# A change to a kernel

A Trainium2 kernel in Tile for eight cores. Each change is traced through the code before it is run; then its result is given, and at the end why.

## The reference

~~~python
import numpy as np
import jax
import jax.numpy as jnp
def _softmax(x, axis=-1):
    return jax.nn.softmax(x, axis=axis)
def _gelu(x):
    return jax.nn.gelu(x, approximate=True)
def _silu(x):
    return jax.nn.silu(x)
def _sigmoid(x):
    return jax.nn.sigmoid(x)
def _layernorm(x, axis=-1, eps=1e-05):
    m = jnp.mean(x, axis=axis, keepdims=True)
    v = jnp.var(x, axis=axis, keepdims=True)
    return (x - m) / jnp.sqrt(v + eps)
def _scatter_add(tgt, idx, src, axis=0):
    return tgt.at[idx].add(src)
def _segment_sum(src, seg, n):
    return jax.ops.segment_sum(src, seg, n)
kernel_name = 'mk_adaln_d1_jaxref_r4_e0b12a'
def setup_float32(seed: int=0):
    np.random.seed(seed)
    _w = jnp.asarray
    def _L0_attn_setup():
        import jax, jax.numpy as jnp
        import numpy as np
        key = jax.random.key(0)
        k1, k2, k3 = jax.random.split(key, 3)
        N, S, D = (8, 512, 256)
        x = jax.random.normal(k1, (N, S, D), dtype=jnp.float32)
        std = np.sqrt(2.0 / D).astype(np.float32)
        w_lhs = jax.random.normal(k2, (1, 1, D), dtype=jnp.float32) * std
        w_rhs = jax.random.normal(k3, (1, 1, D), dtype=jnp.float32) * std
        return {'x': x, 'w_lhs': w_lhs, 'w_rhs': w_rhs}
    _L0_attn_in = _L0_attn_setup()
    def _L0_ffn_setup():
        import jax, jax.numpy as jnp
        import numpy as np
        HIDDEN = 256
        INTER = 1024
        key = jax.random.key(0)
        k1, k2, k3, k4, k5 = jax.random.split(key, 5)
        hidden_states = jax.random.normal(k1, (4, 512, HIDDEN), dtype=jnp.float32)
        W1 = jax.random.normal(k2, (HIDDEN, INTER), dtype=jnp.float32) * (1.0 / np.sqrt(HIDDEN))
        b1 = jax.random.normal(k3, (INTER,), dtype=jnp.float32) * 0.02
        W2 = jax.random.normal(k4, (INTER, HIDDEN), dtype=jnp.float32) * (1.0 / np.sqrt(INTER))
        b2 = jax.random.normal(k5, (HIDDEN,), dtype=jnp.float32) * 0.02
        return {'hidden_states': hidden_states, 'W1': W1, 'b1': b1, 'W2': W2, 'b2': b2}
    _L0_ffn_in = _L0_ffn_setup()
    _L0_c = _w((lambda *s: np.random.randn(*s).astype(np.float32) * 0.05)(8, 256))
    _L0_wmod = _w((lambda *s: np.random.randn(*s).astype(np.float32) * 0.05)(256, 6 * 256) * 256 ** (-0.5))
    _d = {'L0_attn_x': _L0_attn_in['x'], 'L0_attn_w_lhs': _L0_attn_in['w_lhs'], 'L0_attn_w_rhs': _L0_attn_in['w_rhs'], 'L0_ffn_W1': _L0_ffn_in['W1'], 'L0_ffn_b1': _L0_ffn_in['b1'], 'L0_ffn_W2': _L0_ffn_in['W2'], 'L0_ffn_b2': _L0_ffn_in['b2'], 'L0_c': _L0_c, 'L0_wmod': _L0_wmod}
    _x0 = _d['L0_attn_x']
    _d['L0_attn_x'] = jax.random.normal(jax.random.fold_in(jax.random.key(0), 1), (8, 1024, 256), dtype=_x0.dtype)
    del _x0
    return _d
def reference_float32(L0_attn_x, L0_attn_w_lhs, L0_attn_w_rhs, L0_ffn_W1, L0_ffn_b1, L0_ffn_W2, L0_ffn_b2, L0_c, L0_wmod):
    def _L0_attn_ref(x, w_lhs, w_rhs):
        import jax, jax.numpy as jnp
        import numpy as np
        lhs = x * w_lhs
        rhs = x * w_rhs
        scores = jnp.einsum('nsd,ntd->nst', lhs, rhs)
        attn = jax.nn.softmax(scores, axis=2)
        return jnp.einsum('nst,ntd->nsd', attn, x)
    def _L0_ffn_ref(hidden_states, W1, b1, W2, b2):
        import jax, jax.numpy as jnp
        import numpy as np
        HIDDEN = 256
        INTER = 1024
        h = jax.nn.relu(jnp.einsum('bsh,hi->bsi', hidden_states, W1) + b1)
        return jnp.einsum('bsi,ih->bsh', h, W2) + b2
    x = L0_attn_x
    mod = (_silu(L0_c) @ L0_wmod).reshape(L0_c.shape[0], 6, 1, -1)
    sa, ca, ga, sb, cb, gb = (mod[:, 0], mod[:, 1], mod[:, 2], mod[:, 3], mod[:, 4], mod[:, 5])
    ga = (2 * (ga >= 0) - 1) * jnp.maximum(jnp.abs(ga), 0.25)
    gb = (2 * (gb >= 0) - 1) * jnp.maximum(jnp.abs(gb), 0.25)
    h = _layernorm(x, axis=-1) * (1 + ca) + sa
    x = x + ga * _L0_attn_ref(h, L0_attn_w_lhs, L0_attn_w_rhs)
    h = _layernorm(x, axis=-1) * (1 + cb) + sb
    x = x + gb * _L0_ffn_ref(h, L0_ffn_W1, L0_ffn_b1, L0_ffn_W2, L0_ffn_b2)
    return x
_drawn_inputs = setup_float32
def setup_float32(seed=0):
    import zlib
    import numpy as np
    out = dict(_drawn_inputs(seed))
    spreads = {}
    factors = {'L0_attn_w_lhs': 8.0, 'L0_attn_w_rhs': 8.0, 'L0_ffn_b1': 8.0, 'L0_ffn_b2': 8.0}
    for name, (base, spread) in spreads.items():
        noise = np.random.default_rng([zlib.crc32(name.encode()), seed]).standard_normal(out[name].shape)
        drawn = base * np.exp(spread * noise) if base else spread * noise
        out[name] = jnp.asarray(drawn.astype(out[name].dtype))
    for name, factor in factors.items():
        out[name] = (out[name] * factor).astype(out[name].dtype)
    return out
def setup_inputs():
    return {k: jnp.asarray(v).astype(jnp.bfloat16) for k, v in setup_float32(0).items()}
def reference(**inputs):
    out = reference_float32(**{k: v.astype(jnp.float32) for k, v in inputs.items()})
    return jax.tree.map(lambda v: v.astype(jnp.bfloat16), out)
~~~

## The kernel

This version passes the check below.

~~~python
from concourse import bass, mybir
from concourse.libnrt import PhysicalAddress, logical_to_physical_core_id, get_dma_mask_from_physical
from concourse.masks import make_identity
ET = mybir.EngineType
ALU = mybir.AluOpType
ACT = mybir.ActivationFunctionType
AX = mybir.AxisListType
BF = mybir.dt.bfloat16
F32 = mybir.dt.float32
def input_shard_spec():
    return {"L0_attn_x": (("core_a", "core_b", "hbm"), None, None),
            "L0_c": (("core_a", "core_b", "hbm"), None)}
def gather_to_rank0(tc, cc, srcs, slots, ov):
    nc = tc.nc
    for arm in tc.SwitchCoreId(engines=[ET.Pool, ET.SP], n=256):
        base = arm.logical - arm.logical % 8
        r = arm.logical % 8
        node = arm.pa.node_id
        root = PhysicalAddress.from_phys(logical_to_physical_core_id(base, node), node)
        if r == 0:
            cc.wait_entry_barrier(synchronizes=[])
            total = 0
            for q in range(1, 8):
                total += bin(get_dma_mask_from_physical(logical_to_physical_core_id(base + q, node), root.phys)).count("1")
            for j in range(len(srcs)):
                if j < len(srcs) - 1:
                    nc.sync.dma_start(out=ov[:, 0, j, :], in_=srcs[j][:])
                if j == len(srcs) - 2:
                    nc.sync.dma_start(out=ov[:, 0, j + 1, :], in_=srcs[j + 1][:])
                cc.wait_inc(cc.sems[j], total, acquire=[slots[j][:]])
                nc.sync.dma_start(out=ov[:, 1:8, j, :], in_=slots[j][:, 1:8, :])
        else:
            mask = get_dma_mask_from_physical(arm.pa.phys, root.phys)
            for j in range(len(srcs)):
                cc.remote_dma(slots[j][:, r, :], srcs[j][:], remote_sem=cc.sems[j],
                              pid=root.pnc, routing_id=root.rid, dma_engine_mask=mask)
def kernel(tc, ins, outs):
    nc = tc.nc
    x, out = ins["L0_attn_x"], outs[0]
    NB = 8
    TOP, SHIFT, VSCALE = 84.0, 78.0, 2.0 ** -10
    ov = out[:, :, :].rearrange("r (p j) d -> p r j d", j=NB)
    xv = x[0, :, :].rearrange("(p j) d -> p j d", j=NB)
    with tc.sbuf_pool(name="const", bufs=1) as cp, \
            tc.sbuf_pool(name="work", bufs=2) as wp, \
            tc.psum_pool(name="psV", bufs=2) as psV, \
            tc.psum_pool(name="psT", bufs=2) as psT:
        psS_scope = tc.psum_pool(name="psS", bufs=2)
        psS = psS_scope.__enter__()
        slots = [cp.tile([128, 8, 256], BF, name=f"ev{j}") for j in range(NB)]
        res = [cp.tile([128, 256], BF, name=f"res{j}") for j in range(NB)]
        with tc.collective(replica_groups=[list(range(8))], shared_outs=[e[:] for e in slots], sems=NB) as cc:
            with tc.manual_schedule(engines={ET.PE, ET.Activation, ET.DVE, ET.Pool, ET.SP}):
                cT = cp.tile([128, 2], BF, name="cT")
                wlr = cp.tile([128, 2, 2], BF, name="wlr")
                nc.scalar.dma_start(out=cT[:], in_=ins["L0_c"][0, :].rearrange("(k p) -> p k", p=128))
                nc.scalar.preload_act_table_set("natural_log_exp_and_others")
                xa = cp.tile([128, 8, 256], BF, name="xa")
                wm = [cp.tile([128, 2, 512], BF, name=f"wm{h}") for h in range(3)]
                wmv = ins["L0_wmod"][:, :].rearrange("(k p) n -> p k n", p=128)
                w1 = cp.tile([128, 2, 1024], BF, name="w1")
                w2 = cp.tile([128, 8, 256], BF, name="w2")
                b1 = cp.tile([128, 8], BF, name="b1")
                b2 = cp.tile([128, 2], BF, name="b2")
                nc.sync.dma_start(out=xa[:, 0:2, :], in_=xv[:, 0:2, :])
                nc.sync.dma_start(out=xa[:, 2:4, :], in_=xv[:, 2:4, :])
                nc.sync.dma_start(out=wlr[:, 0, :], in_=ins["L0_attn_w_lhs"][0, 0, :].rearrange("(k p) -> p k", p=128))
                nc.sync.dma_start(out=wlr[:, 1, :], in_=ins["L0_attn_w_rhs"][0, 0, :].rearrange("(k p) -> p k", p=128))
                nc.sync.dma_start(out=wm[0][:], in_=wmv[:, :, 0:512])
                nc.sync.dma_start(out=wm[1][:], in_=wmv[:, :, 512:1024])
                nc.sync.dma_start(out=wm[2][:], in_=wmv[:, :, 1024:1536])
                nc.sync.dma_start(out=xa[:, 4:8, :], in_=xv[:, 4:8, :])
                nc.sync.dma_start(out=b2[:], in_=ins["L0_ffn_b2"][:].rearrange("(k p) -> p k", p=128))
                nc.sync.dma_start(out=w2[:], in_=ins["L0_ffn_W2"][:, :].rearrange("(k p) n -> p k n", p=128))
                nc.sync.dma_start(out=w1[:], in_=ins["L0_ffn_W1"][:, :].rearrange("(k p) n -> p k n", p=128))
                nc.sync.dma_start(out=b1[:], in_=ins["L0_ffn_b1"][:].rearrange("(k p) -> p k", p=128))
                zero = cp.tile([128, 512], BF, name="zero")
                nc.vector.memset(zero[:], 0.0)
                ident = cp.tile([128, 128], BF, name="ident")
                make_identity(nc, ident[:])
                eps = cp.tile([128, 1], F32, name="eps")
                nc.vector.memset(eps[:], 1e-5)
                one = cp.tile([128, 1], F32, name="one")
                nc.vector.memset(one[:], 1.0)
                ones = cp.tile([128, 128], BF, name="ones")
                nc.gpsimd.memset(ones[:], 1.0)
                vv = cp.tile([128, NB, 257], BF, name="vv")
                nc.gpsimd.memset(vv[:, :, 256:257], VSCALE)
                pw = psS.tile([128, 2, 512], F32, name="pw", tag="a")
                for n in range(11):
                    nc.tensor.matmul(pw[:, 0, :], lhsT=zero[:, 0:128], rhs=zero[:], start=True, stop=True)
                st = cp.tile([128, 8, 6], F32, name="st")
                mv = cp.tile([128, 8, 2], F32, name="mv")
                rs = cp.tile([128, 8], F32, name="rs")
                xn = [cp.tile([128, 256], BF, name=f"xn{i}") for i in range(NB)]
                def stats(*blocks):
                    for i in blocks:
                        nc.vector.bn_stats(out=st[:, i, :], in_=xa[:, i, :])
                    for i in blocks:
                        nc.vector.bn_aggr(out=mv[:, i, :], in_=st[:, i, :])
                def normalise(i):
                    nc.vector.tensor_scalar(out=xn[i][:], in0=xa[:, i, :], scalar1=mv[:, i, 0:1],
                                            scalar2=rs[:, i:i + 1], op0=ALU.subtract, op1=ALU.mult)
                def rstd(a, b):
                    nc.scalar.activation(out=rs[:, a:b], in_=mv[:, a:b, 1], func=ACT.Ln, bias=eps[:])
                    nc.scalar.activation(out=rs[:, a:b], in_=rs[:, a:b], func=ACT.Exp, scale=-0.5)
                u = cp.tile([128, 2], F32, name="u")
                ua = cp.tile([128, 2], F32, name="ua")
                sgn = cp.tile([128, 2], F32, name="sgn")
                th = cp.tile([128, 2], F32, name="th")
                sc = cp.tile([128, 2], BF, name="sc")
                nc.gpsimd.tensor_scalar(out=th[:], in0=cT[:], scalar1=-80.0, scalar2=None, op0=ALU.max)
                nc.scalar.activation(out=th[:], in_=th[:], func=ACT.Exp, scale=-1.0)
                nc.scalar.activation(out=th[:], in_=th[:], func=ACT.Ln, bias=one[:])
                nc.scalar.activation(out=th[:], in_=th[:], func=ACT.Exp, scale=-1.0)
                nc.gpsimd.tensor_tensor(out=u[:], in0=wlr[:, 0, :], in1=wlr[:, 1, :], op=ALU.mult)
                nc.gpsimd.tensor_scalar(out=sgn[:], in0=u[:], scalar1=0.0, scalar2=2.0, op0=ALU.is_ge, op1=ALU.mult)
                nc.gpsimd.tensor_tensor(out=sc[:], in0=th[:], in1=cT[:], op=ALU.mult)
                nc.gpsimd.tensor_scalar(out=sgn[:], in0=sgn[:], scalar1=1.0, scalar2=None, op0=ALU.subtract)
                nc.gpsimd.tensor_tensor(out=ua[:], in0=u[:], in1=sgn[:], op=ALU.mult)
                nc.gpsimd.tensor_scalar(out=ua[:], in0=ua[:], scalar1=1e-37, scalar2=None, op0=ALU.max)
                mod = cp.tile([128, 6, 2], F32, name="mod")
                def columns(name, *parts):
                    pm = psV.tile([128, 4 * len(parts)], F32, name=name, tag="v")
                    for q, h in enumerate(parts):
                        for col in range(4):
                            c = 4 * q + col
                            for k in range(2):
                                nc.tensor.matmul(pm[:, c:c + 1], lhsT=wm[h][:, k, col * 128:(col + 1) * 128],
                                                 rhs=sc[:, k:k + 1], start=(k == 0), stop=(k == 1))
                    return pm
                stats(0, 1)
                rstd(0, 2)
                stats(2, 3)
                rstd(2, 4)
                nc.scalar.activation(out=ua[:], in_=ua[:], func=ACT.Ln)
                nc.scalar.activation(out=ua[:], in_=ua[:], func=ACT.Exp, scale=0.5)
                pm = columns("pm0", 0)
                normalise(0)
                normalise(1)
                normalise(2)
                normalise(3)
                ab = cp.tile([128, 2, 2], F32, name="ab")
                nc.vector.tensor_tensor(out=ab[:, 0, :], in0=pm[:, 0:2], in1=ua[:], op=ALU.mult)
                nc.vector.scalar_tensor_tensor(out=ab[:, 1, :], in0=pm[:, 2:4], scalar=1.0, in1=ua[:], op0=ALU.add, op1=ALU.mult)
                nc.vector.tensor_copy(out=mod[:, 0:2, :].rearrange("p a b -> p (a b)"), in_=pm[:])
                aT = [cp.tile([128, 2, 512], BF, name=f"aT{h}") for h in range(2)]
                bT = cp.tile([128, 2, 1024], BF, name="bT")
                sq = [cp.tile([128, 2, 512], BF, name=f"sq{h}") for h in range(2)]
                nb = [cp.tile([128, 1], F32, name=f"nb{h}") for h in range(2)]
                def transposes(h):
                    pts = [psT.tile([128, 512], BF, name=f"ptx{h}{k}", tag="t") for k in range(2)]
                    for j in range(4):
                        for k in range(2):
                            nc.tensor.transpose(pts[k][:, j * 128:(j + 1) * 128], xn[h * 4 + j][:, k * 128:(k + 1) * 128], ident[:])
                    return pts
                def fill_a(h, k, pts, engine):
                    if engine == "A":
                        nc.scalar.activation(out=aT[h][:, k, :], in_=pts[k][:], func=ACT.Identity, bias=ab[:, 0, k:k + 1], scale=ab[:, 1, k:k + 1])
                    else:
                        nc.vector.tensor_scalar(out=aT[h][:, k, :], in0=pts[k][:], scalar1=ab[:, 1, k:k + 1], scalar2=ab[:, 0, k:k + 1],
                                                op0=ALU.mult, op1=ALU.add)
                def fill_b(h, k):
                    nc.vector.tensor_scalar(out=bT[:, k, h * 512:(h + 1) * 512], in0=aT[h][:, k, :], scalar1=sgn[:, k:k + 1], scalar2=None, op0=ALU.mult)
                def norms(h):
                    pn = psV.tile([128, 512], F32, name=f"pn{h}", tag="v")
                    for k in range(2):
                        nc.tensor.matmul(pn[:], lhsT=ones[:], rhs=sq[h][:, k, :], start=(k == 0), stop=(k == 1))
                    return pn
                def largest(h, pn):
                    nc.vector.tensor_reduce(out=nb[h][:], in_=pn[:], axis=AX.X, op=ALU.max, negate=True)
                P = cp.tile([128, NB, 1024], BF, name="P")
                def pair_scores(i, n):
                    ps = psS.tile([128, 2, 512], F32, name=f"S{i}{n}", tag="a")
                    for k in (1, 0):
                        for q in range(2):
                            nc.tensor.matmul(ps[:, q, :], lhsT=bT[:, k, (i + q) * 128:(i + q + 1) * 128], rhs=aT[n][:, k, :],
                                             start=(k == 1), stop=(k == 0))
                    return ps
                def pair_exponent(i, n, ps, shift):
                    nc.scalar.activation(out=P[:, i:i + 2, n * 512:(n + 1) * 512], in_=ps[:], func=ACT.Exp, bias=shift[:], scale=1.0)
                pts = transposes(0)
                pm = columns("pm12", 1, 2)
                fill_a(0, 0, pts, "A")
                fill_a(0, 1, pts, "D")
                fill_b(0, 1)
                fill_b(0, 0)
                nc.gpsimd.tensor_tensor(out=sq[0][:, 1, :], in0=aT[0][:, 1, :], in1=aT[0][:, 1, :], op=ALU.mult)
                nc.scalar.activation(out=sq[0][:, 0, :], in_=aT[0][:, 0, :], func=ACT.Square)
                s00 = pair_scores(0, 0)
                junk = cp.tile([128, 256], F32, name="junk")
                nm7 = cp.tile([128, 1], F32, name="nm7")
                nc.scalar.activation(out=junk[:], in_=xa[:, 7, :], func=ACT.Copy, scale=-1.0 / 4096, accum_out=nm7[:])
                nc.scalar.activation(out=junk[:], in_=xa[:, 7, :], func=ACT.Square, scale=1.0 / 16, bias=nm7[:], accum_out=mv[:, 7, 1:2])
                stats(4, 5, 6)
                nc.vector.tensor_copy(out=mod[:, 2:6, :].rearrange("p a b -> p (a b)"), in_=pm[:])
                pn = norms(0)
                s20 = pair_scores(2, 0)
                nc.gpsimd.tensor_scalar(out=mv[:, 7, 0:1], in0=nm7[:], scalar1=-16.0, scalar2=None, op0=ALU.mult)
                rstd(4, 8)
                largest(0, pn)
                nC0 = cp.tile([128, 1], F32, name="nC0")
                for i in range(4, 8):
                    normalise(i)
                gt = cp.tile([128, 2, 2], F32, name="gt")
                sg_ = cp.tile([128, 2, 2], F32, name="sg_")
                g_ = mod[:, 2:6:3, :]
                nc.gpsimd.tensor_scalar(out=sg_[:], in0=g_, scalar1=0.0, scalar2=2.0, op0=ALU.is_ge, op1=ALU.mult)
                nc.gpsimd.tensor_scalar(out=sg_[:], in0=sg_[:], scalar1=1.0, scalar2=None, op0=ALU.subtract)
                nc.gpsimd.tensor_tensor(out=gt[:], in0=sg_[:], in1=g_, op=ALU.mult)
                nc.gpsimd.tensor_scalar(out=gt[:], in0=gt[:], scalar1=0.25, scalar2=None, op0=ALU.max)
                nc.gpsimd.tensor_scalar(out=nC0[:], in0=nb[0][:], scalar1=TOP, scalar2=-SHIFT, op0=ALU.add, op1=ALU.min)
                pair_exponent(0, 0, s00, nC0)
                nc.gpsimd.tensor_scalar(out=mod[:, 1:5:3, :], in0=mod[:, 1:5:3, :], scalar1=1.0, scalar2=None, op0=ALU.add)
                nc.gpsimd.tensor_tensor(out=gt[:], in0=gt[:], in1=sg_[:], op=ALU.mult)
                cols = cp.tile([128, 4, 2], BF, name="cols")
                g1 = cp.tile([128, 2], F32, name="g1")
                nc.gpsimd.tensor_tensor(out=g1[:], in0=mod[:, 1, :], in1=gt[:, 0, :], op=ALU.mult)
                nc.gpsimd.tensor_tensor(out=cols[:, 1, :], in0=mod[:, 0, :], in1=gt[:, 0, :], op=ALU.mult)
                nc.gpsimd.tensor_scalar(out=cols[:, 0, :], in0=g1[:], scalar1=VSCALE, scalar2=None, op0=ALU.mult)
                nc.gpsimd.tensor_copy(out=cols[:, 2, :], in_=gt[:, 1, :])
                nc.gpsimd.tensor_tensor(out=cols[:, 3, :], in0=b2[:], in1=gt[:, 1, :], op=ALU.mult)
                sp = [cp.tile([128, 2, 256], BF, name=f"sp{h}") for h in range(2)]
                def spread(h):
                    pg = psV.tile([128, 2, 2, 128], F32, name=f"pg{h}", tag="v")
                    for v in range(2):
                        for k in range(2):
                            nc.tensor.matmul(pg[:, v, k, :], lhsT=cols[:, 2 * h + v, k:k + 1].to_broadcast([128, 128]), rhs=ident[:], start=True, stop=True)
                    return pg
                def keep(h, pg):
                    nc.scalar.activation(out=sp[h][:].rearrange("p a b -> p (a b)"), in_=pg[:].rearrange("p a b c -> p (a b c)"), func=ACT.Copy)
                def values(*blocks):
                    for i in blocks:
                        nc.vector.tensor_tensor(out=vv[:, i, 0:256], in0=xn[i][:], in1=sp[0][:, 0, :], op=ALU.mult)
                pts = transposes(1)
                pg0 = spread(0)
                pg1 = spread(1)
                fill_a(1, 0, pts, "A")
                fill_a(1, 1, pts, "D")
                keep(0, pg0)
                for k in (1, 0):
                    nc.vector.tensor_tensor(out=sq[1][:, k, :], in0=aT[1][:, k, :], in1=aT[1][:, k, :], op=ALU.mult)
                pair_exponent(2, 0, s20, nC0)
                s01 = pair_scores(0, 1)
                pn = norms(1)
                s21 = pair_scores(2, 1)
                values(0, 1, 2)
                largest(1, pn)
                nC1 = cp.tile([128, 1], F32, name="nC1")
                okC = cp.tile([128, 1], F32, name="okC")
                nc.vector.tensor_scalar(out=nC1[:], in0=nb[1][:], scalar1=TOP, scalar2=nC0[:], op0=ALU.add, op1=ALU.min)
                keep(1, pg1)
                pair_exponent(0, 1, s01, nC1)
                pair_exponent(2, 1, s21, nC1)
                values(3)
                fill_b(1, 1)
                fill_b(1, 0)
                nc.vector.tensor_tensor(out=okC[:], in0=nC1[:], in1=nC0[:], op=ALU.is_equal)
                xg = cp.tile([128, NB * 256], F32, name="xg")
                def row256(t, i):
                    return t[:, i * 256:(i + 1) * 256]
                for i in range(NB):
                    nc.gpsimd.tensor_tensor(out=row256(xg, i), in0=xa[:, i, :], in1=sp[0][:, 1, :], op=ALU.add)
                values(4, 5, 6, 7)
                w2g = cp.tile([128, 8, 256], BF, name="w2g")
                for k in range(8):
                    nc.vector.tensor_tensor(out=w2g[:, k, :], in0=w2[:, k, :], in1=sp[1][:, 0, :], op=ALU.mult)
                po = [None] * NB
                def attend(i, pool, tag, part=range(8)):
                    if part[0] == 0:
                        po[i] = pool.tile([128, 257], F32, name=f"po{i}", tag=tag)
                    for t in part:
                        nc.tensor.matmul(po[i][:], lhsT=P[:, t, i * 128:(i + 1) * 128], rhs=vv[:, t, :], start=(t == 0), stop=(t == 7))
                def mirrored(t):
                    pm_ = psV.tile([128, 2, 512], BF, name=f"mr{t}", tag="v")
                    for q in range(2):
                        for i in range(4):
                            nc.tensor.transpose(pm_[:, q, i * 128:(i + 1) * 128], P[:, i, (t + q) * 128:(t + q + 1) * 128], ident[:])
                    return pm_
                attend(0, psT, "t", range(0, 4))
                attend(1, psT, "t", range(0, 4))
                pair_exponent(4, 1, pair_scores(4, 1), nC1)
                m4, m6 = mirrored(4), mirrored(6)
                nc.vector.tensor_copy(out=P[:, 4:6, 0:512], in_=m4[:])
                nc.scalar.activation(out=P[:, 6:8, 0:512], in_=m6[:], func=ACT.Copy)
                pair_exponent(6, 1, pair_scores(6, 1), nC1)
                attend(0, psT, "t", range(4, 8))
                attend(1, psT, "t", range(4, 8))
                attend(2, psV, "v")
                attend(3, psV, "v")
                psS_scope.__exit__(None, None, None)
                psA_scope = tc.psum_pool(name="psA", bufs=4)
                psA = psA_scope.__enter__()
                x2T = cp.tile([128, 2, 1024], BF, name="x2T")
                x1 = cp.tile([128, NB * 256], F32, name="x1")
                xb = cp.tile([128, NB * 256], F32, name="xb")
                x2 = [cp.tile([128, 256], BF, name=f"x2{i}") for i in range(NB)]
                s2 = [cp.tile([128, 6], F32, name=f"s2{i}") for i in range(NB)]
                lc = cp.tile([128, NB], F32, name="lc")
                rl = cp.tile([128, NB], F32, name="rl")
                m2 = cp.tile([128, NB, 2], F32, name="m2")
                r2 = cp.tile([128, NB], F32, name="r2")
                nmr = cp.tile([128, NB], F32, name="nmr")
                def sums(g):
                    pair = (2 * g, 2 * g + 1)
                    for i in pair:
                        nc.vector.tensor_scalar(out=lc[:, i:i + 1], in0=po[i][:, 256:257], scalar1=1e-37, scalar2=None, op0=ALU.max)
                    nc.vector.reciprocal(out=rl[:, pair[0]:pair[1] + 1], in_=lc[:, pair[0]:pair[1] + 1])
                def residual(i):
                    nc.vector.scalar_tensor_tensor(out=row256(x1, i), in0=po[i][:, 0:256], scalar=rl[:, i:i + 1], in1=row256(xg, i),
                                                   op0=ALU.mult, op1=ALU.add)
                    nc.gpsimd.tensor_tensor(out=row256(xb, i), in0=row256(x1, i), in1=sp[1][:, 1, :], op=ALU.add)
                def spreads(*blocks):
                    for i in blocks:
                        nc.vector.bn_stats(out=s2[i][:], in_=row256(x1, i))
                    for i in blocks:
                        nc.vector.bn_aggr(out=m2[:, i, :], in_=s2[i][:])
                def scales(g):
                    sl = slice(2 * g, 2 * g + 2)
                    nc.scalar.activation(out=r2[:, sl], in_=m2[:, sl, 1], func=ACT.Ln, bias=eps[:])
                    nc.scalar.activation(out=r2[:, sl], in_=r2[:, sl], func=ACT.Exp, scale=-0.5)
                def centre(g):
                    for i in (2 * g, 2 * g + 1):
                        nc.vector.tensor_scalar(out=x2[i][:], in0=row256(x1, i), scalar1=m2[:, i, 0:1], scalar2=r2[:, i:i + 1],
                                                op0=ALU.subtract, op1=ALU.mult)
                def centre_act(g):
                    sl = slice(2 * g, 2 * g + 2)
                    nc.gpsimd.tensor_tensor(out=nmr[:, sl], in0=m2[:, sl, 0], in1=r2[:, sl], op=ALU.mult)
                    nc.gpsimd.tensor_scalar(out=nmr[:, sl], in0=nmr[:, sl], scalar1=-1.0, scalar2=None, op0=ALU.mult)
                    for i in (2 * g, 2 * g + 1):
                        nc.scalar.activation(out=x2[i][:], in_=row256(x1, i), func=ACT.Identity, bias=nmr[:, i:i + 1], scale=r2[:, i:i + 1])
                def turn(g):
                    p2 = psT.tile([128, 2, 256], BF, name=f"p2{g}", tag="t")
                    for k in range(2):
                        for q in range(2):
                            nc.tensor.transpose(p2[:, k, q * 128:(q + 1) * 128], x2[2 * g + q][:, k * 128:(k + 1) * 128], ident[:])
                    for k in range(2):
                        nc.scalar.activation(out=x2T[:, k, g * 256:(g + 1) * 256], in_=p2[:, k, :], func=ACT.Identity,
                                             bias=mod[:, 3, k:k + 1], scale=mod[:, 4, k:k + 1])
                hs = [cp.tile([128, 8, 256], BF, name=f"hs{g}") for g in range(4)]
                def ffn1(g, chunks, engines):
                    for n, e in zip(chunks, engines):
                        ph = psA.tile([128, 256], F32, name=f"ph{g}{n}", tag="a")
                        for k in range(2):
                            nc.tensor.matmul(ph[:], lhsT=w1[:, k, n * 128:(n + 1) * 128], rhs=x2T[:, k, g * 256:(g + 1) * 256], start=(k == 0), stop=(k == 1))
                        if e == "A":
                            nc.scalar.activation(out=hs[g][:, n, :], in_=ph[:], func=ACT.Relu, bias=b1[:, n:n + 1], scale=1.0)
                        else:
                            nc.vector.tensor_scalar(out=hs[g][:, n, :], in0=ph[:], scalar1=b1[:, n:n + 1], scalar2=0.0, op0=ALU.add, op1=ALU.max)
                def ffn2_into(i, pf):
                    g, q = i // 2, i % 2
                    for n in range(8):
                        nc.tensor.matmul(pf[:], lhsT=hs[g][:, n, q * 128:(q + 1) * 128], rhs=w2g[:, n, :], start=(n == 0), stop=(n == 7))
                def finish(i, pf):
                    nc.vector.tensor_tensor(out=res[i][:], in0=pf[:], in1=row256(xb, i), op=ALU.add)
                def ffn2(i):
                    pf = psV.tile([128, 256], F32, name=f"pf{i}", tag="v")
                    ffn2_into(i, pf)
                    finish(i, pf)
                okb = cp.tile([128, NB], BF, name="okb")
                col1 = cp.tile([128, 1], BF, name="col1")
                nc.gpsimd.memset(col1[:], 1.0)
                count = cp.tile([1, 1], mybir.dt.int32, name="count")
                def in_range():
                    nc.vector.tensor_scalar(out=okb[:], in0=lc[:], scalar1=1e-32 * VSCALE, scalar2=okC[:], op0=ALU.is_ge, op1=ALU.mult)
                def tally():
                    pk = psT.tile([1, NB], F32, name="pk", tag="t")
                    nc.tensor.matmul(pk[:], lhsT=col1[:], rhs=okb[:], start=True, stop=True)
                    return pk
                def report(pk):
                    with nc.allow_low_precision(reason="a count of at most 1024"):
                        nc.vector.tensor_reduce(out=count[:], in_=pk[:], axis=AX.X, op=ALU.add)
                def true_max():
                    with tc.For_i(0, NB) as i:
                        c128, c256 = bass.ds(i * 128, 128), bass.ds(i * 256, 256)
                        Pr = wp.tile([128, 1024], BF, name="Pr")
                        nm = wp.tile([128, 2], F32, name="nm")
                        ps = []
                        for n in range(2):
                            p_ = psA.tile([128, 512], F32, name=f"M{n}", tag="a")
                            for k in range(2):
                                nc.tensor.matmul(p_[:], lhsT=bT[:, k, c128], rhs=aT[n][:, k, :], start=(k == 0), stop=(k == 1))
                            nc.vector.tensor_reduce(out=nm[:, n:n + 1], in_=p_[:], axis=AX.X, op=ALU.max, negate=True)
                            ps.append(p_)
                        nc.vector.tensor_tensor(out=nm[:, 0:1], in0=nm[:, 0:1], in1=nm[:, 1:2], op=ALU.min)
                        for n in range(2):
                            nc.scalar.activation(out=Pr[:, n * 512:(n + 1) * 512], in_=ps[n][:], func=ACT.Exp, bias=nm[:, 0:1], scale=1.0)
                        pt = psT.tile([128, NB, 128], BF, name="Mt", tag="t")
                        for t in range(NB):
                            nc.tensor.transpose(pt[:, t, :], Pr[:, t * 128:(t + 1) * 128], ident[:])
                        PT = wp.tile([128, NB, 128], BF, name="PT")
                        nc.vector.tensor_copy(out=PT[:], in_=pt[:])
                        pq = psA.tile([128, 257], F32, name="pq", tag="a")
                        for t in range(NB):
                            nc.tensor.matmul(pq[:], lhsT=PT[:, t, :], rhs=vv[:, t, :], start=(t == 0), stop=(t == 7))
                        rq = wp.tile([128, 1], F32, name="rq")
                        nc.vector.reciprocal(out=rq[:], in_=pq[:, 256:257])
                        xq = wp.tile([128, 256], F32, name="xq")
                        nc.vector.scalar_tensor_tensor(out=xq[:], in0=pq[:, 0:256], scalar=rq[:], in1=xg[:, c256], op0=ALU.mult, op1=ALU.add)
                        sq = wp.tile([128, 6], F32, name="sq")
                        nc.vector.bn_stats(out=sq[:], in_=xq[:])
                        mq = wp.tile([128, 2], F32, name="mq")
                        nc.vector.bn_aggr(out=mq[:], in_=sq[:])
                        rr = wp.tile([128, 1], F32, name="rr")
                        nc.scalar.activation(out=rr[:], in_=mq[:, 1:2], func=ACT.Ln, bias=eps[:])
                        nc.scalar.activation(out=rr[:], in_=rr[:], func=ACT.Exp, scale=-0.5)
                        yq = wp.tile([128, 256], BF, name="yq")
                        nc.vector.tensor_scalar(out=yq[:], in0=xq[:], scalar1=mq[:, 0:1], scalar2=rr[:], op0=ALU.subtract, op1=ALU.mult)
                        nc.vector.tensor_tensor(out=xb[:, c256], in0=xq[:], in1=sp[1][:, 1, :], op=ALU.add)
                        nc.vector.tensor_copy(out=x1[:, c256], in_=xq[:])
                        nc.vector.tensor_copy(out=m2[:, bass.ds(i, 1), :].rearrange("p a b -> p (a b)"), in_=mq[:])
                        nc.vector.tensor_copy(out=r2[:, bass.ds(i, 1)], in_=rr[:])
                        pz = psT.tile([128, 2, 128], BF, name="pz", tag="t")
                        for k in range(2):
                            nc.tensor.transpose(pz[:, k, :], yq[:, k * 128:(k + 1) * 128], ident[:])
                        for k in range(2):
                            nc.scalar.activation(out=x2T[:, k, c128], in_=pz[:, k, :], func=ACT.Identity,
                                                 bias=mod[:, 3, k:k + 1], scale=mod[:, 4, k:k + 1])
                sums(0)
                residual(0)
                residual(1)
                spreads(0, 1)
                scales(0)
                centre_act(0)
                attend(4, psA, "a")
                attend(5, psA, "a")
                sums(1)
                residual(2)
                residual(3)
                spreads(2, 3)
                scales(1)
                attend(6, psV, "v")
                turn(0)
                sums(2)
                residual(4)
                residual(5)
                centre(1)
                attend(7, psV, "v")
                ffn1(0, range(0, 3), "AAA")
                sums(3)
                in_range()
                pk = tally()
                residual(6)
                report(pk)
                ffn1(0, range(3, 7), "DADA")
                residual(7)
                ffn1(0, range(7, 8), "D")
                turn(1)
                spreads(4, 5)
                spreads(6, 7)
                pf01 = [psV.tile([128, 256], F32, name=f"pf{i}", tag="v") for i in range(2)]
                for i in range(2):
                    ffn2_into(i, pf01[i])
                good = nc.values_load(count[0:1, 0:1], min_val=0, max_val=1024)
                with tc.If(good < 1024):
                    true_max()
                    ffn1(0, range(8), "ADADADAD")
                    for i in range(2):
                        ffn2_into(i, pf01[i])
                scales(2)
                finish(0, pf01[0])
                ffn1(1, range(8), "ADADADAD")
                scales(3)
                centre(2)
                finish(1, pf01[1])
                centre(3)
                ffn2(2)
                turn(2)
                ffn2(3)
                turn(3)
                ffn1(2, range(8), "DDADADAD")
                ffn2(4)
                ffn2(5)
                ffn1(3, range(8), "ADADADAD")
                ffn2(6)
                for half, (pool, tag) in enumerate(((psV, "v"), (psT, "t"))):
                    cs = slice(half * 128, half * 128 + 128)
                    pf = pool.tile([128, 128], F32, name=f"pf7{half}", tag=tag)
                    for n in range(8):
                        nc.tensor.matmul(pf[:], lhsT=hs[3][:, n, 128:256], rhs=w2g[:, n, cs], start=(n == 0), stop=(n == 7))
                    nc.vector.tensor_tensor(out=res[7][:, cs], in0=pf[:], in1=row256(xb, 7)[:, cs], op=ALU.add)
            psA_scope.__exit__(None, None, None)
            gather_to_rank0(tc, cc, res, slots, ov)
~~~

## The check

Each version is built for the chip and then run in the instruction-level simulator with its race detector on. The run must end, and the outputs must be finite and agree with the reference within bounds. A version can fail by a data race, a semaphore race, a deadlock, NaN or inf, wrong values, a read of memory that it has not written, or a refusal by the build. The simulator fills memory that was never written with NaN and refuses most reads of bytes that still belong to an earlier tile. Tile gives a tile its slot at its first write; tiles of one tag take their slots in the order in which the code first writes them, while other ready work may be reordered; a deadlock over slots is found when the kernel is built.

## Change 1, to the kernel above

~~~diff
--- before.py
+++ after.py
@@ -68,8 +68,8 @@
                 nc.sync.dma_start(out=wlr[:, 1, :], in_=ins["L0_attn_w_rhs"][0, 0, :].rearrange("(k p) -> p k", p=128))
                 nc.sync.dma_start(out=wm[0][:], in_=wmv[:, :, 0:512])
                 nc.sync.dma_start(out=wm[1][:], in_=wmv[:, :, 512:1024])
+                nc.sync.dma_start(out=xa[:, 4:8, :], in_=xv[:, 4:8, :])
                 nc.sync.dma_start(out=wm[2][:], in_=wmv[:, :, 1024:1536])
-                nc.sync.dma_start(out=xa[:, 4:8, :], in_=xv[:, 4:8, :])
                 nc.sync.dma_start(out=b2[:], in_=ins["L0_ffn_b2"][:].rearrange("(k p) -> p k", p=128))
                 nc.sync.dma_start(out=w2[:], in_=ins["L0_ffn_W2"][:, :].rearrange("(k p) n -> p k n", p=128))
                 nc.sync.dma_start(out=w1[:], in_=ins["L0_ffn_W1"][:, :].rearrange("(k p) n -> p k n", p=128))
@@ -87,7 +87,7 @@
                 vv = cp.tile([128, NB, 257], BF, name="vv")
                 nc.gpsimd.memset(vv[:, :, 256:257], VSCALE)
                 pw = psS.tile([128, 2, 512], F32, name="pw", tag="a")
-                for n in range(11):
+                for n in range(9):
                     nc.tensor.matmul(pw[:, 0, :], lhsT=zero[:, 0:128], rhs=zero[:], start=True, stop=True)
                 st = cp.tile([128, 8, 6], F32, name="st")
                 mv = cp.tile([128, 8, 2], F32, name="mv")
@@ -120,26 +120,32 @@
                 nc.gpsimd.tensor_tensor(out=ua[:], in0=u[:], in1=sgn[:], op=ALU.mult)
                 nc.gpsimd.tensor_scalar(out=ua[:], in0=ua[:], scalar1=1e-37, scalar2=None, op0=ALU.max)
                 mod = cp.tile([128, 6, 2], F32, name="mod")
-                def columns(name, *parts):
-                    pm = psV.tile([128, 4 * len(parts)], F32, name=name, tag="v")
-                    for q, h in enumerate(parts):
-                        for col in range(4):
-                            c = 4 * q + col
-                            for k in range(2):
-                                nc.tensor.matmul(pm[:, c:c + 1], lhsT=wm[h][:, k, col * 128:(col + 1) * 128],
-                                                 rhs=sc[:, k:k + 1], start=(k == 0), stop=(k == 1))
-                    return pm
+                def columns(pm, c0, h):
+                    for col in range(4):
+                        for k in range(2):
+                            nc.tensor.matmul(pm[:, c0 + col:c0 + col + 1], lhsT=wm[h][:, k, col * 128:(col + 1) * 128],
+                                             rhs=sc[:, k:k + 1], start=(k == 0), stop=(k == 1))
                 stats(0, 1)
                 rstd(0, 2)
                 stats(2, 3)
                 rstd(2, 4)
                 nc.scalar.activation(out=ua[:], in_=ua[:], func=ACT.Ln)
                 nc.scalar.activation(out=ua[:], in_=ua[:], func=ACT.Exp, scale=0.5)
-                pm = columns("pm0", 0)
+                pts = [None, None]
+                def transposes(h, *blocks):
+                    if blocks[0] == 0:
+                        pts[:] = [psT.tile([128, 512], BF, name=f"ptx{h}{k}", tag="t") for k in range(2)]
+                    for j in blocks:
+                        for k in range(2):
+                            nc.tensor.transpose(pts[k][:, j * 128:(j + 1) * 128], xn[h * 4 + j][:, k * 128:(k + 1) * 128], ident[:])
                 normalise(0)
                 normalise(1)
                 normalise(2)
                 normalise(3)
+                pm = psV.tile([128, 4], F32, name="pm0", tag="v")
+                transposes(0, 0, 1)
+                columns(pm, 0, 0)
+                transposes(0, 2, 3)
                 ab = cp.tile([128, 2, 2], F32, name="ab")
                 nc.vector.tensor_tensor(out=ab[:, 0, :], in0=pm[:, 0:2], in1=ua[:], op=ALU.mult)
                 nc.vector.scalar_tensor_tensor(out=ab[:, 1, :], in0=pm[:, 2:4], scalar=1.0, in1=ua[:], op0=ALU.add, op1=ALU.mult)
@@ -148,12 +154,6 @@
                 bT = cp.tile([128, 2, 1024], BF, name="bT")
                 sq = [cp.tile([128, 2, 512], BF, name=f"sq{h}") for h in range(2)]
                 nb = [cp.tile([128, 1], F32, name=f"nb{h}") for h in range(2)]
-                def transposes(h):
-                    pts = [psT.tile([128, 512], BF, name=f"ptx{h}{k}", tag="t") for k in range(2)]
-                    for j in range(4):
-                        for k in range(2):
-                            nc.tensor.transpose(pts[k][:, j * 128:(j + 1) * 128], xn[h * 4 + j][:, k * 128:(k + 1) * 128], ident[:])
-                    return pts
                 def fill_a(h, k, pts, engine):
                     if engine == "A":
                         nc.scalar.activation(out=aT[h][:, k, :], in_=pts[k][:], func=ACT.Identity, bias=ab[:, 0, k:k + 1], scale=ab[:, 1, k:k + 1])
@@ -164,8 +164,9 @@
                     nc.vector.tensor_scalar(out=bT[:, k, h * 512:(h + 1) * 512], in0=aT[h][:, k, :], scalar1=sgn[:, k:k + 1], scalar2=None, op0=ALU.mult)
                 def norms(h):
                     pn = psV.tile([128, 512], F32, name=f"pn{h}", tag="v")
-                    for k in range(2):
-                        nc.tensor.matmul(pn[:], lhsT=ones[:], rhs=sq[h][:, k, :], start=(k == 0), stop=(k == 1))
+                    parts = 2 - h
+                    for k in range(parts):
+                        nc.tensor.matmul(pn[:], lhsT=ones[:], rhs=sq[h][:, k, :], start=(k == 0), stop=(k == parts - 1))
                     return pn
                 def largest(h, pn):
                     nc.vector.tensor_reduce(out=nb[h][:], in_=pn[:], axis=AX.X, op=ALU.max, negate=True)
@@ -179,8 +180,8 @@
                     return ps
                 def pair_exponent(i, n, ps, shift):
                     nc.scalar.activation(out=P[:, i:i + 2, n * 512:(n + 1) * 512], in_=ps[:], func=ACT.Exp, bias=shift[:], scale=1.0)
-                pts = transposes(0)
-                pm = columns("pm12", 1, 2)
+                pm12 = psV.tile([128, 8], F32, name="pm12", tag="v")
+                columns(pm12, 0, 1)
                 fill_a(0, 0, pts, "A")
                 fill_a(0, 1, pts, "D")
                 fill_b(0, 1)
@@ -188,12 +189,17 @@
                 nc.gpsimd.tensor_tensor(out=sq[0][:, 1, :], in0=aT[0][:, 1, :], in1=aT[0][:, 1, :], op=ALU.mult)
                 nc.scalar.activation(out=sq[0][:, 0, :], in_=aT[0][:, 0, :], func=ACT.Square)
                 s00 = pair_scores(0, 0)
+                columns(pm12, 4, 2)
                 junk = cp.tile([128, 256], F32, name="junk")
                 nm7 = cp.tile([128, 1], F32, name="nm7")
                 nc.scalar.activation(out=junk[:], in_=xa[:, 7, :], func=ACT.Copy, scale=-1.0 / 4096, accum_out=nm7[:])
                 nc.scalar.activation(out=junk[:], in_=xa[:, 7, :], func=ACT.Square, scale=1.0 / 16, bias=nm7[:], accum_out=mv[:, 7, 1:2])
-                stats(4, 5, 6)
-                nc.vector.tensor_copy(out=mod[:, 2:6, :].rearrange("p a b -> p (a b)"), in_=pm[:])
+                for i in (4, 5, 6):
+                    nc.vector.bn_stats(out=st[:, i, :], in_=xa[:, i, :])
+                    if i == 5:
+                        nc.vector.tensor_copy(out=mod[:, 2:6, :].rearrange("p a b -> p (a b)"), in_=pm12[:])
+                for i in (4, 5, 6):
+                    nc.vector.bn_aggr(out=mv[:, i, :], in_=st[:, i, :])
                 pn = norms(0)
                 s20 = pair_scores(2, 0)
                 nc.gpsimd.tensor_scalar(out=mv[:, 7, 0:1], in0=nm7[:], scalar1=-16.0, scalar2=None, op0=ALU.mult)
@@ -207,9 +213,9 @@
                 g_ = mod[:, 2:6:3, :]
                 nc.gpsimd.tensor_scalar(out=sg_[:], in0=g_, scalar1=0.0, scalar2=2.0, op0=ALU.is_ge, op1=ALU.mult)
                 nc.gpsimd.tensor_scalar(out=sg_[:], in0=sg_[:], scalar1=1.0, scalar2=None, op0=ALU.subtract)
+                nc.gpsimd.tensor_scalar(out=nC0[:], in0=nb[0][:], scalar1=TOP, scalar2=-SHIFT, op0=ALU.add, op1=ALU.min)
                 nc.gpsimd.tensor_tensor(out=gt[:], in0=sg_[:], in1=g_, op=ALU.mult)
                 nc.gpsimd.tensor_scalar(out=gt[:], in0=gt[:], scalar1=0.25, scalar2=None, op0=ALU.max)
-                nc.gpsimd.tensor_scalar(out=nC0[:], in0=nb[0][:], scalar1=TOP, scalar2=-SHIFT, op0=ALU.add, op1=ALU.min)
                 pair_exponent(0, 0, s00, nC0)
                 nc.gpsimd.tensor_scalar(out=mod[:, 1:5:3, :], in0=mod[:, 1:5:3, :], scalar1=1.0, scalar2=None, op0=ALU.add)
                 nc.gpsimd.tensor_tensor(out=gt[:], in0=gt[:], in1=sg_[:], op=ALU.mult)
@@ -221,8 +227,8 @@
                 nc.gpsimd.tensor_copy(out=cols[:, 2, :], in_=gt[:, 1, :])
                 nc.gpsimd.tensor_tensor(out=cols[:, 3, :], in0=b2[:], in1=gt[:, 1, :], op=ALU.mult)
                 sp = [cp.tile([128, 2, 256], BF, name=f"sp{h}") for h in range(2)]
-                def spread(h):
-                    pg = psV.tile([128, 2, 2, 128], F32, name=f"pg{h}", tag="v")
+                def spread(h, pool, tag):
+                    pg = pool.tile([128, 2, 2, 128], F32, name=f"pg{h}", tag=tag)
                     for v in range(2):
                         for k in range(2):
                             nc.tensor.matmul(pg[:, v, k, :], lhsT=cols[:, 2 * h + v, k:k + 1].to_broadcast([128, 128]), rhs=ident[:], start=True, stop=True)
@@ -232,14 +238,15 @@
                 def values(*blocks):
                     for i in blocks:
                         nc.vector.tensor_tensor(out=vv[:, i, 0:256], in0=xn[i][:], in1=sp[0][:, 0, :], op=ALU.mult)
-                pts = transposes(1)
-                pg0 = spread(0)
-                pg1 = spread(1)
+                transposes(1, 0, 1, 2, 3)
+                pg0 = spread(0, psV, "v")
+                pg1 = spread(1, psV, "v")
                 fill_a(1, 0, pts, "A")
                 fill_a(1, 1, pts, "D")
                 keep(0, pg0)
                 for k in (1, 0):
                     nc.vector.tensor_tensor(out=sq[1][:, k, :], in0=aT[1][:, k, :], in1=aT[1][:, k, :], op=ALU.mult)
+                nc.vector.tensor_tensor(out=sq[1][:, 0, :], in0=sq[1][:, 0, :], in1=sq[1][:, 1, :], op=ALU.add)
                 pair_exponent(2, 0, s20, nC0)
                 s01 = pair_scores(0, 1)
                 pn = norms(1)
@@ -347,9 +354,9 @@
                             nc.scalar.activation(out=hs[g][:, n, :], in_=ph[:], func=ACT.Relu, bias=b1[:, n:n + 1], scale=1.0)
                         else:
                             nc.vector.tensor_scalar(out=hs[g][:, n, :], in0=ph[:], scalar1=b1[:, n:n + 1], scalar2=0.0, op0=ALU.add, op1=ALU.max)
-                def ffn2_into(i, pf):
+                def ffn2_into(i, pf, part=range(8)):
                     g, q = i // 2, i % 2
-                    for n in range(8):
+                    for n in part:
                         nc.tensor.matmul(pf[:], lhsT=hs[g][:, n, q * 128:(q + 1) * 128], rhs=w2g[:, n, :], start=(n == 0), stop=(n == 7))
                 def finish(i, pf):
                     nc.vector.tensor_tensor(out=res[i][:], in0=pf[:], in1=row256(xb, i), op=ALU.add)
@@ -447,7 +454,6 @@
                 ffn1(0, range(7, 8), "D")
                 turn(1)
                 spreads(4, 5)
-                spreads(6, 7)
                 pf01 = [psV.tile([128, 256], F32, name=f"pf{i}", tag="v") for i in range(2)]
                 for i in range(2):
                     ffn2_into(i, pf01[i])
@@ -460,16 +466,21 @@
                 scales(2)
                 finish(0, pf01[0])
                 ffn1(1, range(8), "ADADADAD")
-                scales(3)
                 centre(2)
                 finish(1, pf01[1])
+                spreads(6, 7)
+                ffn2(2)
+                pf3 = psV.tile([128, 256], F32, name="pf3", tag="v")
+                ffn2_into(3, pf3, range(0, 3))
+                turn(2)
+                scales(3)
+                ffn2_into(3, pf3, range(3, 8))
+                finish(3, pf3)
+                ffn1(2, range(0, 4), "DADA")
                 centre(3)
-                ffn2(2)
-                turn(2)
-                ffn2(3)
+                ffn1(2, range(4, 8), "ADAD")
+                ffn2(4)
                 turn(3)
-                ffn1(2, range(8), "DDADADAD")
-                ffn2(4)
                 ffn2(5)
                 ffn1(3, range(8), "ADADADAD")
                 ffn2(6)
~~~

### Trace

1. The hunks, in order.
- The `xa[:, 4:8, :]` load moves ahead of the `wm[2]` load on the SP queue.
- Warm-up matmuls into `pw` drop from 11 to 9.
- `columns` now takes a tile and a column offset. `transposes` takes blocks and keeps its tiles in the list `pts`. `pm0` is filled between two halves of `transposes(0, ...)`.
- The old `transposes` is removed.
- `norms(h)` contracts `2 - h` parts.
- `pm12` (psV, tag "v") is filled in two calls, with `pair_scores(0, 0)` between them.
- The copy of `pm12` into `mod` sits between two `bn_stats`.
- `nC0` moves up on Pool.
- `spread` takes a pool and tag, and `sq[1][:, 0, :]` receives an in-place add.
- `ffn2_into` takes a `part`.
- `spreads(6, 7)` moves after the `If`, and the tail is reordered with `pf3` split 0..2 and 3..7.

2. Loads and warm-up. `xa[:, 4:8, :]` and `wm[2]` are different tiles, and each is still written by one complete DMA before its first reader in the code. Tile generates the waits. `pw` is never read, so nine matmuls in place of eleven change no value.

3. Does every user of `pts` see the right tiles? `transposes(0, 0, 1)` has `blocks[0] == 0`, so it makes ptx00 and ptx01 and writes columns 0–255 from xn[0], xn[1]. `transposes(0, 2, 3)` has `blocks[0] == 2`, keeps those tiles, and writes columns 256–511 from xn[2], xn[3]. `fill_a(0, ...)` takes `pts[k]` while tracing, before the list changes. `transposes(1, 0, 1, 2, 3)` then makes ptx10 and ptx11 and fills all 512 columns. Their psT slots come free when the two `fill_a(0, ...)` reads finish, and those precede them in the code. All columns read are written.

4. `pm0` between the transposes. PE order is blocks 0 and 1, eight column matmuls, then blocks 2 and 3. `start=True` clears bits over the whole bank, so could it damage something? `pm0` has its own psV bank, and the transposes write psT banks. Within `pm0` each column finishes its k=0, k=1 pair before the next column starts, so a later clear meets only finished sums, whose data stays. The DVE order is normalise 0..3, then `ab`. PE needs xn[0..3] and `sc`, neither of which depends on `ab`. No cycle arises.

5. `pm12` in two parts. `columns(pm12, 0, 1)` uses wm[1] and columns 0–3, and `columns(pm12, 4, 2)` uses wm[2] and columns 4–7. The first clear at column 4 touches bits of finished columns 0–3 only; per the Trainium skill's PSUM page a `first_mm` clears bits, not data. Column c of the old call was 4*q + col with parts (1, 2), the same numbering. The copy reads `pm12[:]`, eight columns, into `mod[:, 2:6, :]`, also eight values.

6. Can that copy close a cycle? DVE: fill_a(0,1), fill_b(0,1), fill_b(0,0), bn_stats 4, bn_stats 5, copy, bn_stats 6, three bn_aggr, largest(0). The copy waits for PE's second `columns`, which follows s00. s00 needs bT and aT[0], that is both fills and ACT's fill_a(0,0), all ahead of the copy. It also needs a psS slot: pw and s00 are two tiles over two slots. It closes without a cycle. `bn_aggr` 4, 5, 6 still each follow their own `bn_stats`, and `mv[:, 7, 1:2]` comes from ACT, so `rstd(4, 8)` reads written bytes.

7. psV slots, two of them, in first-write order: pm0 (0), pm12 (1), pn0 (0, after the DVE reads of pm0), pg0 (1, after the mod copy), pg1 (0, after largest(0)), pn1 (after keep(0)). Each release is by an instruction standing earlier in the code. `spread(0, psV, "v")` and `spread(1, psV, "v")` keep the old pool, so bank counts stay 2 + 2 + 4 = 8.

8. `nC0` moved up on Pool. It reads `nb[0]`, written by `largest(0, pn)` on DVE. That waits for norms(0), hence for Pool's `sq[0][:, 1, :]` product, which is earlier on Pool. The `gt` operations now behind it are not inputs to norms(0). Operands are SBUF, legal for Pool. No cycle.

9. norms(1) with one part. For h=1, parts=1: k=0 has start true and stop true. The operand is `sq[1][:, 0, :]`, after the add with `sq[1][:, 1, :]`, so the contraction over 128 partitions gives the same total. The add's output and first input coincide exactly; element for element this is safe, and both are SBUF bf16 on DVE. Is the extra bf16 rounding harmful? The norm feeds only `nb[1]`, then `nC1`, a shift bounded by `nC0` with slack `TOP`. Per-term rounding is below half a percent and averages out. If `nC1` differs from `nC0`, `okC` is 0 and the count drops below 1024, which takes `true_max()`. Either way the output holds.

10. `spreads(6, 7)` after the `If`. It reads x1 blocks 6 and 7, written by residual(6) and residual(7) before the branch, or by `true_max`. In the taken case m2 is recomputed from the new x1, giving the same statistics. `scales(3)` comes after it, and `centre(3)` after that. `spreads(4, 5)` stays before, and `scales(2)` follows the branch, using either m2.

11. The tail's psV slots. pf0 and pf1 hold both. pf2 needs finish(0), pf3 needs finish(1), both earlier on DVE. pf3: n=0 start, n=1, 2; then turn(2) writes a psT bank; then n=3..7 with start false, stop at 7. No other `first_mm` enters pf3's bank meanwhile, since pf2 has its own. So the partial sum survives, and `finish(3)` follows n=7.

12. Cycles in the tail. turn(2) on PE needs centre(2), ahead on DVE of spreads(6, 7) and finish(2). ACT: the turn(2) evacuation, scales(3), then the ACT half of ffn1(2, 0..3). DVE: finish(2), finish(3), chunks 0 and 2 of ffn1(2), centre(3), chunks 5 and 7. scales(3) waits on spreads(6, 7), already passed. centre(3) waits on scales(3), which waits on nothing after it.
- `zip(range(0, 4), "DADA")` and `zip(range(4, 8), "ADAD")` cover all eight chunks before ffn2(4).
- turn(3) follows centre(3), and ffn1(3) follows turn(3).
- pf4, pf5 and pf6 each follow the finish that frees their slot.

13. Names. No surviving line uses `pm` for the eight-column tile: the mod copy uses `pm12`. `spread` calls pass all three arguments. The `ffn2_into(i, pf01[i])` calls inside and before the branch use the default range(8), restarting at n=0.

14. Forecast: no fault was met. The riskiest new access is the split accumulation in pf3 around turn(2). It is closed by `start=(n == 0)` with n running 3..7 in the second call, and by psT's separate banks. Next is the rounded norm, closed by the fallback through `okC`. A pass is expected.

Verdict before the run: it passes the check (chance of passing: 94 in 100).

### Result

The version passed the check.

## Why change 1 passed

A near version produced NaN or inf:

~~~text
concourse.bass_interp.WorkerFailure: Worker process crashed during simulation: 1 (exit code 1), 2 (exit code 1), 3 (exit code 1), 4 (exit code 1), 5 (exit code 1), 6 (exit code 1), 7 (exit code 1), 8 (exit code 1)
Worker 1 raised bass_rust.NonfiniteError: ptx01_222 has 65536 nan elements, 100%
(The other workers' errors are in this exception's `raised`, and on stderr.)
~~~

From that version to this one:

~~~diff
--- before.py
+++ after.py
@@ -139,12 +139,12 @@
                         for k in range(2):
                             nc.tensor.transpose(pts[k][:, j * 128:(j + 1) * 128], xn[h * 4 + j][:, k * 128:(k + 1) * 128], ident[:])
+                normalise(0)
+                normalise(1)
+                normalise(2)
+                normalise(3)
                 pm = psV.tile([128, 4], F32, name="pm0", tag="v")
                 transposes(0, 0, 1)
                 columns(pm, 0, 0)
                 transposes(0, 2, 3)
-                normalise(0)
-                normalise(1)
-                normalise(2)
-                normalise(3)
                 ab = cp.tile([128, 2, 2], F32, name="ab")
                 nc.vector.tensor_tensor(out=ab[:, 0, :], in0=pm[:, 0:2], in1=ua[:], op=ALU.mult)
~~~

The easiest place to break is the interleaving of `transposes` with `columns`. `transposes(0, 0, 1)` and `transposes(0, 2, 3)` read `xn[h * 4 + j]` for j = 0 to 3, and the only writers of xn[0..3] are `normalise(0)` to `normalise(3)`. In this version those four calls stand above both transposes, so each transpose is ordered behind the write of its block.

In the near version the calls stand below `transposes(0, 2, 3)`; that is the only difference in the printed lines. When the transposes are traced, `xn` then has no writer, and the later write is only held back behind the read. The rule that code order decides this follows from Tile's tracking of dependencies by access history. The NaN fill of unwritten memory is the check's own rule.

The message fits: `ptx01` is the k = 1 tile of half 0, of shape [128, 512], and 128 × 512 = 65536, so "65536 nan elements, 100%" means all four blocks came from unwritten `xn`. The message does not name the reader; likely it is `fill_a(0, 1, pts, "D")`. What such a read returns on a chip is not shown here; the near version was run only in the simulator.

The split `pm12`, `pf3` and the relocated `spreads(6, 7)` keep their writers ahead of their readers too.

The trace in hindsight. Step 4 decided it, though thinly: it sets "The DVE order is normalise 0..3, then `ab`" beside "PE needs xn[0..3] and `sc`", and uses them to exclude a cycle. It does not say that the transposes must be traced after the normalises for `xn` to be written at all; step 3 checks that the columns of `pts` are filled, not that their source is. The near run shows that this order was a real risk, which step 14 does not list. The pass settles, at the build, that the slot order of step 7 does not deadlock, and, in the simulator, the norm rounded once more in step 9 and the split accumulation of step 11. No step rested on left-out lines.

To carry over. When calls are interleaved or helpers split, check for each tile read by a relocated call that its writer still stands earlier in the code. Tile orders a read only behind writes already traced.
